# A change to a kernel

A Trainium2 kernel in Tile. Each change is traced through the code before it is run; then its result is given, and at the end why.

## The inputs

The reference program's inputs, by name, type and shape:

~~~text
x: float32 [4096, 256]
adj: float32 [4096, 4096]
L0_gnn_W: float32 [256, 256]
L0_gnn_b: float32 [256]
L0_gnn_a: float32 [8, 64]
L1_gnn_weight: float32 [256, 256]
L1_gnn_bias: float32 [256]
L2_gnn_W1: float32 [64, 256]
L2_gnn_W2: float32 [64, 64]
L2_gnn_W3: float32 [64, 256]
L2_gnn_U1: float32 [2, 256, 256]
L2_gnn_U2: float32 [2, 256, 256]
L2_gnn_ln_g: float32 [256]
L2_gnn_ln_b: float32 [256]
L3_gnn_W: float32 [512, 256]
L3_gnn_b: float32 [256]
~~~

## The kernel

This version passes the check below. Parts that the changes do not touch are left out, as marked.

~~~python
import math
from contextlib import ExitStack
import concourse.bass as bass
import concourse.tile as tile
from concourse import mybir
from concourse._compat import with_exitstack
from concourse.masks import make_identity
F32 = mybir.dt.float32
I32 = mybir.dt.int32
F32R = mybir.dt.float32r
BF16 = mybir.dt.bfloat16
FP8 = mybir.dt.float8e4
# ... lines 13 to 18 left out
PSUM = bass.MemoryType.PSUM
DRAM = bass.MemoryType.DRAM
P = 128
# ... lines 22 to 30 left out
TOPS = 40
# ... lines 32 to 36 left out
class Net:
# ... lines 38 to 40 left out
        self.N, self.D = self.x.shape
        self.NB = self.N // P
        assert self.D == 256 and self.N % 1024 == 0 and self.N <= 4096
        self.rows = lambda a: a.rearrange("(b p) d -> p b d", p=P)
    def constants(self):
        nc = self.nc
        pool = self.ctx.enter_context(self.tc.tile_pool(name="const", bufs=1))
        self.ident = pool.tile([P, P], F32, name="ident")
# ... lines 49 to 67 left out
    def layernorm(self, pool, dst, src, engine=None):
# ... lines 69 to 72 left out
    def transposed(self, psum, pool, src, name, bufs=2, out=None):
        nc = self.nc
        n = src.shape[1]
        if out is None:
            out = pool.tile([P, 2, n * P], F32, name=name, bufs=bufs)
        for c in range(2):
            ps = psum.tile([P, 512], F32, name="ps_tp")
            for q in range(n):
                nc.tensor.transpose(ps[:, q * P:(q + 1) * P], src[:, q, c * P:(c + 1) * P], self.ident)
            nc.scalar.copy(out[:, c, :], ps[:, :n * P])
        return out
# ... lines 84 to 92 left out
    def split(self, dst, src):
        self.nc.scalar.copy(dst[:, 0, :], src)
        self.nc.vector.tensor_sub(dst[:, 1, :], src, dst[:, 0, :].bitcast(F32))
    def open_x(self):
        pool = self.ctx.enter_context(self.tc.tile_pool(name="x", bufs=1, side="right"))
        self.X = pool.tile([P, self.NB, self.D], F32, name="X")
    def open_split(self):
        pool = self.ctx.enter_context(self.tc.tile_pool(name="split", bufs=1))
        self.XD = pool.tile([P, self.NB, 2, self.D], F32R, name="XD")
# ... lines 102 to 107 stand in the diff
        self.IT = min(1024, N)
        self.nad = pool.tile([N // self.IT, P, NB, self.IT], U8, name="nad")
        self.adjs = pool.tile([self.NB, P, self.NB, P], F32, name="adjs")
    def keep(self, pool, a, b, g, G=8):
        nc = self.nc
        to = self.adjs[b, :, g * G:(g + 1) * G, :]
        k = b - g * G
        if not 0 <= k < G:
            nc.sync.dma_start(to, a.bitcast(F32))
            return
        own = pool.tile([P, P], F32R, name="adj_own")
        nc.gpsimd.tensor_add(own, a[:, k, :].bitcast(F32), self.ident)
        nc.sync.dma_start(to[:, k, :], own.bitcast(F32))
        for part in (slice(0, k), slice(k + 1, G)):
            if part.start < part.stop:
                nc.sync.dma_start(to[:, part, :], a[:, part, :].bitcast(F32))
    def adj_product(self, pool, ps, b, rhs, bufs=3, G=4):
# ... lines 125 to 140 left out
    def adj_pieces(self, pool, nas, b, G=8):
        nc = self.nc
        at = b * P % self.IT
        if at == 0:
            nas[:] = self.bytes_of(pool, b)
        pieces = []
# ... lines 147 to 155 left out
    def layer0(self):
        nc, tc, NB, D, N = self.nc, self.tc, self.NB, self.D, self.N
        H, C = 8, 32
        C1 = C + 1
        IT = min(1024, N)
        Q = IT // P
        keep = self.ctx.enter_context(tc.tile_pool(name="l0k", bufs=1, space=DRAM))
        self.fits = keep.tile([1, 1], I32, name="fits")
        with ExitStack() as ctx:
            pool = ctx.enter_context(tc.tile_pool(name="l0", bufs=1))
            dram = ctx.enter_context(tc.tile_pool(name="l0d", bufs=1, space=DRAM))
# ... lines 167 to 182 left out
            X, xr = self.X, self.rows(self.x)
            gp = ctx.enter_context(tc.tile_pool(name="l0gm", bufs=1))
            work = ctx.enter_context(tc.tile_pool(name="l0w", bufs=2))
            psum = ctx.enter_context(tc.tile_pool(name="l0ps", bufs=2, space=PSUM))
# ... lines 187 to 262 left out
        with self.tc.If(self.nc.values_load(self.fits, min_val=0, max_val=1) == 0):
            self.general0()
    def factors0(self, wp, ps, both, nlc, fac):
        nc, NB = self.nc, self.NB
# ... lines 267 to 272 left out
        pt = ps.tile([P, 512], F32, name="ps_tp")
# ... lines 274 to 302 left out
    def sums0(self, both, nlc, fac, lpd, nad, zd, gmd, then):
        nc, tc, NB, D, N = self.nc, self.tc, self.NB, self.D, self.N
        H, C = 8, 32
        C1 = C + 1
        W = H * C1
        IT = min(1024, N)
        with ExitStack() as ctx:
            wp = ctx.enter_context(tc.tile_pool(name="l0a", bufs=1))
            work = ctx.enter_context(tc.tile_pool(name="l0aw", bufs=2))
            pre = ctx.enter_context(ExitStack())
            ps = pre.enter_context(tc.tile_pool(name="l0aps", bufs=1, space=PSUM))
# ... lines 314 to 329 left out
            src = wp.tile([P, NB, 2, 2, W], F32R, name="src")
# ... lines 331 to 346 left out
                xT = work.tile([P, 2, 2 * P], F32, name="xT")
# ... lines 348 to 388 left out
            psz = ctx.enter_context(tc.tile_pool(name="l0apz", bufs=4, space=PSUM))
# ... lines 390 to 405 left out
            G = 4
            for b in range(0, NB, 2):
                it, i = divmod(b * P, IT)
                pz = [psz.tile([P, 2, 512], F32, name="pz") for _ in range(2)]
# ... lines 410 to 440 left out
    def general0(self):
        nc, tc, NB, D, X = self.nc, self.tc, self.NB, self.D, self.X
        H, C = 8, 32
        C1 = C + 1
        IT = 512
        Q = IT // P
        G = min(8, NB)
        with ExitStack() as ctx:
# ... lines 449 to 457 left out
            with ExitStack() as pre:
                wp = pre.enter_context(tc.tile_pool(name="l0pre", bufs=1))
                ps = pre.enter_context(tc.tile_pool(name="l0ps", bufs=2, space=PSUM))
# ... lines 461 to 487 left out
            ep = ctx.enter_context(tc.tile_pool(name="l0e", bufs=2))
            ps_bc = ctx.enter_context(tc.tile_pool(name="l0bc", bufs=2, space=PSUM))
            ps_o = ctx.enter_context(tc.tile_pool(name="l0o", bufs=2, space=PSUM))
            ps_t = ctx.enter_context(tc.tile_pool(name="l0t", bufs=1, space=PSUM))
            ps_z = ctx.enter_context(tc.tile_pool(name="l0z", bufs=1, space=PSUM))
            with tc.For_i(0, NB, Q) as i0:
# ... lines 494 to 503 left out
                for q in range(Q):
                    pz = ps_z.tile([P, 512], F32, name="pz")
# ... lines 506 to 513 left out
                def largest(h):
# ... lines 515 to 522 left out
                    pt = ps_t.tile([P, 512], F32, name="pt")
# ... lines 524 to 544 left out
                def attend(h, bc, e0):
                    po = ps_o.tile([C1, IT], F32, name="po")
                    for g in range(NB // 2):
                        e1 = ep.tile([P, 2, IT], F32, name="e1", bufs=3)
                        e2 = ep.tile([P, 2, IT], F32, name="e2", bufs=2)
# ... lines 550 to 564 left out
                    pt = ps_t.tile([P, 512], F32, name="pt")
# ... lines 566 to 575 left out
                ahead = largest(0)
                for h in range(H):
                    now, ahead = ahead, (largest(h + 1) if h + 1 < H else None)
                    attend(h, *now)
                xs = X[:, bass.ds(i0, Q), :]
# ... lines 581 to 587 left out
    def layer1(self):
        nc, tc, NB, D, X = self.nc, self.tc, self.NB, self.D, self.X
        with self.ctx1 as ctx:
            pool, w1, bias, dg = self.pool1, self.weight1, self.bias1, self.diagr
            work = ctx.enter_context(tc.tile_pool(name="l1w", bufs=2))
            psum = ctx.enter_context(tc.tile_pool(name="l1ps", bufs=2, space=PSUM))
            XD = self.XD
            for g in range(NB // 4):
                xT = self.transposed(psum, work, X[:, 4 * g:4 * g + 4, :], "xT")
                for q in range(4):
# ... lines 598 to 601 left out
                    self.split(XD[:, 4 * g + q], ps[:, :D])
            pd = psum.tile([P, 512], F32, name="ps_sup")
            for jc in range(NB):
                nc.tensor.matmul(pd, dg[:, jc:jc + 1].to_broadcast([P, P]), XD[:, jc].rearrange("p s d -> p (s d)"),
                                 start=(jc == 0), stop=(jc == NB - 1))
            row = pool.tile([P, D], F32, name="row1")
            nc.vector.tensor_add(row, pd[:, :D], bias)
            nc.vector.tensor_add(row, row, pd[:, D:])
            nas = []
            ahead = self.adj_pieces(work, nas, 0)
            for b in range(NB):
                ps = psum.tile([P, 512], F32, name="ps_adj")
                now, ahead = ahead, None
                for g, a in enumerate(now):
                    self.keep(work, a, b, g)
                    for k in range(8):
                        jc = g * 8 + k
                        nc.tensor.matmul(ps, a[:, k, :], XD[:, jc].rearrange("p s d -> p (s d)"),
                                         start=(jc == 0), stop=(jc == NB - 1))
                if b + 1 < NB:
                    ahead = self.adj_pieces(work, nas, b + 1)
                xb = X[:, b:b + 1, :]
                nc.vector.tensor_add(xb[:, 0], xb[:, 0], ps[:, :D])
# ... lines 625 to 630 stand in the diff
        HALF = N // 2
        with ExitStack() as ctx:
            pool = ctx.enter_context(tc.tile_pool(name="l2", bufs=1))
            work = ctx.enter_context(tc.tile_pool(name="l2w", bufs=2))
            psum = ctx.enter_context(tc.tile_pool(name="l2ps", bufs=2, space=PSUM))
            ps1 = ctx.enter_context(tc.tile_pool(name="l2ps1", bufs=1, space=PSUM))
            dram = ctx.enter_context(tc.tile_pool(name="l2d", bufs=1, space=DRAM))
            xo = self.xo
            wt = pool.tile([P, 2, 2, D], F32, name="wt")
            wkq = pool.tile([P, 2, 2, A], F32, name="wkq")
            es = [pool.tile([P, 4096], F32, name=f"e{i}") for i in range(3)]
            pre = es[0]
# ... lines 643 to 648 left out
            for c in range(2):
                pt = psum.tile([P, 512], F32, name="ps_tp")
                nc.tensor.transpose(pt[:A, :P], aw1[:, c, :], self.ident)
                nc.scalar.copy(w1[:, c, :], pt[:A, :P])
            for c in range(2):
                pt = psum.tile([P, 512], F32, name="ps_tp")
# ... lines 655 to 657 left out
            affine = pool.tile([P, D], F32, name="affine")
# ... lines 659 to 666 left out
            kT = pool.tile([P, N], F32R, name="kT")
            consts = [math.log(math.sqrt(2 * math.pi) / N), *QUANTILE, -FEW, 0.5 * N, 14.0, 0.75, 0.5, 400.0, CENTRAL[1]]
# ... lines 669 to 677 left out
            above = pool.tile([P, NB], F32, name="above")
            cuts = pool.tile([P, NB], F32, name="cuts")
            hids = pool.tile([P, NB], F32, name="hids")
            ties = pool.tile([P, NB], F32, name="ties")
            M = N // 256
            T = N // 512
# ... lines 684 to 722 stand in the diff
                    for q in range(4):
                        nc.tensor.transpose(pr[:, q * A:(q + 1) * A], qs[:A, g * 512 + q * P:g * 512 + (q + 1) * P],
                                            self.ident[:A, :A])
                    nc.vector.tensor_copy(kr[:, 4 * g:4 * g + 4, :A],
# ... lines 727 to 733 stand in the diff
                nc.vector.tensor_copy(sums[:, 0], pm[A:A + 1, :A])
                nc.vector.tensor_scalar_mul(sums[:, 1], sums[:, 0], -1.0 / N / N)
                pc = psum.tile([P, 512], F32, name="ps_tp")
                nc.tensor.matmul(pc[:, :2 * A + 1], id2.rearrange("p s m -> p (s m)"), mom1, start=True, stop=True)
                nc.vector.tensor_copy(mom, pc[:, :2 * A + 1])
                for c in range(N // 1024):
                    cols = slice(c * 1024, (c + 1) * 1024)
                    kc = qs[:A, cols]
                    nc.vector.tensor_scalar(kc, kc, mom[:A, 2 * A:], None, op0=ALU.subtract)
                    nc.scalar.copy(kT[:A, cols], kc)
                    nc.vector.tensor_sub(kT[A:, cols], kc, kT[:A, cols].bitcast(F32))
                pc = psum.tile([P, 512], F32, name="ps_tp")
                nc.tensor.matmul(pc[:A, :A], sums[:, 0], sums[:, 1], start=True, stop=True)
                nc.vector.tensor_add(mom1[:, A:2 * A], mom1[:, A:2 * A], pc[:A, :A])
# ... lines 748 to 754 stand in the diff
                    for q in range(4):
                        b = 4 * g + q
                        nc.tensor.matmul(pg[:, q * P:(q + 1) * P], qs[A:, b * P:(b + 1) * P], mom[A:, :P],
                                         start=True, stop=True)
                    pg = pg.rearrange("p (q m) -> p q m", q=4)
                    t = qg[:, g % 4 * 256:g % 4 * 256 + 256].rearrange("p (q m) -> p q m", q=4)
                    nc.scalar.copy(t, pg[:, :, :A])
                    nc.vector.tensor_mul(t, t, pg[:, :, A:])
                    nc.vector.tensor_reduce(hvar[:, 4 * g:4 * g + 4], t, AX.X, ALU.add)
# ... lines 764 to 775 left out
            def product(q, out, **exp):
                e2 = out.rearrange("p (c n) -> p c n", n=1024)
                for c in range(HALF // 512):
                    pl = psum.tile([P, 2, 512], F32, name="ps_logit", bufs=2)
# ... lines 780 to 783 left out
                    to = e2[:, c]
# ... lines 785 to 808 left out
            def guessed(step, b):
                above = ABOVE[step]
                e = es[b % 3][:, :N]
                Z = Zs[:, b:b + 1]
# ... lines 813 to 854 left out
                if b < 2:
                    for k in range(4):
                        rest(k)
                    junk = work.tile([P, N], BF16, name="v", bufs=1)
                    nc.vector.scalar_tensor_tensor(junk, e, c1, e, op0=ALU.is_ge, op1=ALU.mult, accum_out=S1)
                else:
                    fs = small("fs", 4)
                    for s in range(2):
                        for i, f in ((0, AF.Relu), (2, AF.Sign)):
# ... lines 864 to 867 left out
                            yield
# ... lines 869 to 874 left out
                fma(c2, S1, ri, w)
                if step == 0:
                    return c2, low, far, thr
                c, gw, sq, lows = (small(n, bufs=2) for n in ("c3", "gw", "sq", "lows"))
# ... lines 879 to 884 stand in the diff
                nc.scalar.mul(gw, gw, ic)
                nc.scalar.activation(sq, gw, AF.Square)
                nc.scalar.mul(gw, gw, ic)
                fma(sq, sq, 1.0, cs[:, 11:12])
                nc.scalar.mul(sq, sq, ri)
                nc.scalar.mul(lows, c, 0.3)
                return c, lows, far, thr, S1, gw, sq
            def nucleus(step, b, c, low, far, thr, S1=None, gw=None, sq=None):
                e = es[b % 3][:, :N]
                Z = Zs[:, b:b + 1]
# ... lines 895 to 940 left out
                kept = small("kept", TOPS, 1)
                nc.vector.tensor_scalar(kept, bef[:, :TOPS], thr, None, op0=ALU.is_lt)
                nc.vector.scalar_tensor_tensor(tmp, top, cut, kept, op0=ALU.is_equal, op1=ALU.mult, accum_out=K)
                r = small("inv", bufs=3)
                nc.vector.tensor_mul(tmp, kept, bef[:, 1:])
                nc.vector.tensor_reduce(r, tmp, AX.X, ALU.max)
                nc.vector.scalar_tensor_tensor(r, Z, 1e-12, r, op0=ALU.mult, op1=ALU.max)
# ... lines 948 to 951 left out
                nc.vector.tensor_reduce(nxt, tmp, AX.X, ALU.min)
                nc.vector.tensor_tensor(nxt, nxt, hi, ALU.min)
                nc.vector.tensor_scalar(rest, cand, cut, None, op0=ALU.is_equal)
                with nc.allow_low_precision(reason="counts up to 16"):
                    nc.vector.tensor_reduce(tin[:, b, :], rest.rearrange("p (j k) -> p j k", k=16), AX.X, ALU.add)
                nc.vector.tensor_tensor_scan(tto[:, b, :], ones.to_broadcast([P, T]), tin[:, b, :], 0.0,
                                             op0=ALU.mult, op1=ALU.add)
                edge = small("edge", T)
                nc.vector.tensor_scalar(edge, tto[:, b, :], K, nxt, op0=ALU.is_gt, op1=ALU.mult)
                nc.vector.tensor_scalar(edge, edge, cut, None, op0=ALU.max)
                yield
                for j in range(T):
# ... lines 964 to 973 stand in the diff
                            if step == 1:
                                xb = whole(diffused(b, whole(diffusion(step, b)), base(step, b)))
# ... lines 976 to 984 stand in the diff
                nc.vector.tensor_scalar(tmp, Zs, 1e30, None, op0=ALU.is_lt)
                nc.vector.scalar_tensor_tensor(ok, Zs, 1e-20, tmp, op0=ALU.is_gt, op1=ALU.mult)
                nc.vector.scalar_tensor_tensor(ok, cuts, 0.0, ok, op0=ALU.is_gt, op1=ALU.mult)
                nc.vector.tensor_tensor(tmp, hids, cuts, ALU.is_lt)
                nc.vector.tensor_mul(ok, ok, tmp)
                nc.vector.tensor_scalar_mul(tmp, Zs, TOP_P)
                nc.vector.tensor_tensor(tmp, above, tmp, ALU.is_lt)
                nc.vector.tensor_mul(ok, ok, tmp)
                nc.vector.tensor_sub(tto, tto, ties.unsqueeze(2).to_broadcast([P, NB, T]))
                nc.vector.tensor_sub(tin, tto, tin)
                flat = lambda t: t.rearrange("p b m -> p (b m)")
                nc.vector.tensor_scalar(flat(tto), flat(tto), 0.0, None, op0=ALU.is_gt)
                nc.vector.scalar_tensor_tensor(flat(tto), flat(tin), 0.0, flat(tto), op0=ALU.is_lt, op1=ALU.mult)
                nc.vector.tensor_reduce(tmp, tto, AX.X, ALU.max)
                nc.vector.scalar_tensor_tensor(ok, tmp, 0.0, ok, op0=ALU.is_equal, op1=ALU.mult)
                pt = psum.tile([P, 512], F32, name="ps_tp")
                nc.tensor.transpose(pt[:NB, :P], ok, self.ident)
                each = work.tile([NB, 1], F32, name="each", bufs=1)
                nc.vector.tensor_reduce(each, pt[:NB, :P], AX.X, ALU.min)
                pt = psum.tile([P, 512], F32, name="ps_tp")
                nc.tensor.transpose(pt[:1, :NB], each, self.ident[:NB, :NB])
                row = work.tile([1, NB + 1], I32, name="row", bufs=1)
                nc.vector.tensor_copy(row[:, :NB], pt[:1, :NB])
                nc.vector.tensor_reduce(row[:, NB:], pt[:1, :NB], AX.X, ALU.min)
                nc.sync.dma_start(rowd, row)
                return rowd
            def exact_scores(b, e=None):
                q = work.tile([P, 2, P], F32R, name="q", bufs=2)
                nc.sync.dma_start(q.bitcast(F32), qd[:, :, bass.ds(b * P, P)])
                if e is None:
                    e = es[(NB - 2) % 3][:, :N]
                whole(product(q, e))
                nb = work.tile([P, 1], F32, name="nb", bufs=1)
                nc.vector.tensor_reduce(nb, e, AX.X, ALU.max)
                nc.vector.tensor_scalar(nb, nb, -1.0, LOG_LIFT, op0=ALU.mult, op1=ALU.add)
                Z = work.tile([P, 1], F32, name="Z", bufs=1)
                nc.scalar.activation(e, e, AF.Exp, bias=nb, accum_out=Z)
                return e, Z
            def exact_nucleus(e, Z):
                CH = 1024
                thr = work.tile([P, 1], F32, name="thr", bufs=1)
                nc.vector.tensor_scalar_mul(thr, Z, TOP_P)
                junk = work.tile([P, N], BF16, name="v", bufs=1)
                t, cand = start[:, 0:1], start[:, 1:2]
                for bit in range(FREE_BITS - 1, -1, -1):
                    S = work.tile([P, 1], F32, name="S", bufs=1)
                    nc.vector.scalar_tensor_tensor(junk, e, cand.bitcast(F32), e, op0=ALU.is_ge, op1=ALU.mult,
                                                   accum_out=S)
                    ok = work.tile([P, 1], I32, name="ok", bufs=1)
                    nc.vector.tensor_tensor(ok, S, thr, ALU.is_ge)
                    t2 = work.tile([P, 1], I32, name="t2", bufs=3)
                    nc.vector.scalar_tensor_tensor(t2, ok, bit, t, op0=ALU.logical_shift_left, op1=ALU.bitwise_or)
                    t = t2
                    if bit:
                        cand = work.tile([P, 1], I32, name="candb")
                        nc.vector.tensor_single_scalar(cand, t, 1 << (bit - 1), op=ALU.bitwise_or)
                tf = t.bitcast(F32)
                S = work.tile([P, 1], F32, name="S", bufs=1)
                nc.vector.scalar_tensor_tensor(junk, e, tf, e, op0=ALU.is_gt, op1=ALU.mult, accum_out=S)
                lim = work.tile([P, 2], F32, name="lim", bufs=1)
                nc.vector.reciprocal(lim[:, 1:2], tf)
                nc.vector.tensor_sub(lim[:, 0:1], thr, S)
                nc.vector.tensor_mul(lim[:, 0:1], lim[:, 0:1], lim[:, 1:2])
                nc.vector.tensor_scalar_mul(lim[:, 1:2], tf, -1.0)
                sums = work.tile([P, N // CH], F32, name="sums", bufs=1)
                before = -1.0
                for c in range(N // CH):
                    ec = e[:, c * CH:(c + 1) * CH]
                    two = work.tile([P, 2, CH], F32, name="v", bufs=1)
                    eq, cnt = two[:, 0, :], two[:, 1, :]
                    nc.vector.tensor_scalar(eq, ec, tf, None, op0=ALU.is_equal)
                    nc.vector.tensor_tensor_scan(cnt, ones.to_broadcast([P, CH]), eq, before, op0=ALU.mult, op1=ALU.add)
                    last = work.tile([P, 1], F32, name="last", bufs=1)
                    nc.vector.tensor_copy(last, cnt[:, CH - 1:CH])
                    before = last
                    nc.vector.scalar_tensor_tensor(eq, cnt, lim[:, 0:1], eq, op0=ALU.is_ge, op1=ALU.mult)
                    nc.vector.scalar_tensor_tensor(ec, ec, tf, ec, op0=ALU.is_ge, op1=ALU.mult)
                    nc.vector.scalar_tensor_tensor(ec, eq, lim[:, 1:2], ec, op0=ALU.mult, op1=ALU.add,
                                                   accum_out=sums[:, c:c + 1])
                r = work.tile([P, 1], F32, name="r", bufs=1)
                nc.vector.tensor_reduce(r, sums, AX.X, ALU.add)
                nc.vector.scalar_tensor_tensor(r, Z, 1e-12, r, op0=ALU.mult, op1=ALU.max)
                nc.vector.reciprocal(r, r)
                return r
            def turn(e, g):
                pt = psum.tile([P, 512], F32, name="ps_tp")
                for k in range(4):
                    jc = 4 * g + k
                    nc.tensor.transpose(pt[:, k * P:(k + 1) * P], e[:, jc * P:(jc + 1) * P], self.ident)
                aT = work.tile([P, 512], F32, name="aT", bufs=2)
                nc.scalar.copy(aT, pt)
                return aT
            def gather(pa, aT, g):
                for k in range(4):
                    jc = 4 * g + k
                    nc.tensor.matmul(pa[:, :D], aT[:, k * P:(k + 1) * P], X[:, jc, :],
                                     start=(jc == 0), stop=(jc == NB - 1))
            def attention(e):
                pa = ps1.tile([P, 512], F32, name="ps_a")
                for g in range(NB // 4):
                    gather(pa, turn(e, g), g)
                return pa
            def diffusion(step, b):
                pr = ps1.tile([P, 512], F32, name="ps_r")
                yield from self.adj_product(work, pr, b, lambda jc: XD[:, jc])
                return pr
# ... lines 1091 to 1099 stand in the diff
                nc.scalar.mul(dif, pr[:, D:], rdeg[:, at(b)])
                nc.vector.scalar_tensor_tensor(dif, pr[:, :D], rdeg[:, at(b)], dif, op0=ALU.mult, op1=ALU.add)
                yield
# ... lines 1103 to 1109 stand in the diff
                yield
                nc.scalar.dma_start(xfd[b], part.bitcast(F32))
            def result(steps):
                try:
                    next(steps)
                except StopIteration as end:
                    return end.value
            def whole(steps):
                while True:
                    try:
                        next(steps)
                    except StopIteration as end:
                        return end.value
            def turned(src, ps):
                for c in range(2):
                    nc.tensor.transpose(ps[:, c * P:(c + 1) * P], src[:, c * P:(c + 1) * P], self.ident)
                xT = work.tile([P, 2, P], F32, name="xT")
                nc.scalar.copy(xT.rearrange("p c i -> p (c i)"), ps[:, :2 * P])
                return xT
            def weighted(xT, pz):
                for c in range(2):
                    nc.tensor.matmul(pz, xT[:, c, :], wt[:, c].rearrange("p k m -> p (k m)"),
                                     start=(c == 0), stop=(c == 1))
# ... lines 1133 to 1161 stand in the diff
                nc.gpsimd.tensor_mul(hb, hb, affine)
                nc.gpsimd.tensor_add(hb, hb, xb[:, 1])
                yield
                self.layernorm(work, h, h, nc.gpsimd)
                yield
# ... lines 1167 to 1211 stand in the diff
                        edge = nucleus(step, b + 1, *guess)
                        if ahead:
                            score, guessing = scores(b + 2, q), guessed(step, b + 2)
                        beside = diffusion(step, b + 1)
                        close, kept = None, None
                        for s in range(8):
                            if s == 0:
                                if b:
                                    if step == 0:
                                        store(b - 1, pa, rs.pop(b - 1))
                                    else:
                                        close = closing(b - 1, pa, rs.pop(b - 1), bases.pop(b - 1))
                                        next(close)
                                difs = diffused(b, pr, xb)
                                next(difs)
                                pa = ps1.tile([P, 512], F32, name="ps_a")
                            if s < 2 and ahead:
                                next(score)
                                next(score)
                                if s == 1:
                                    next(score, None)
                            if step == 1 and b - 2 in done:
                                if s == 2:
                                    pl = psum.tile([P, 2, 512], F32, name="ps_logit", bufs=2)
                                    xT = turned(done[b - 2][:, 0], pl[:, 0])
                                elif s == 3:
                                    pz = weighted(xT, pl[:, 1])
                            for _ in range(pieces[s]):
                                next(beside)
# ... lines 1241 to 1246 stand in the diff
                                    done[b - 1] = v
                            if step == 0:
                                if s == 2:
# ... lines 1250 to 1263 stand in the diff
                            if s < 6:
                                v = result(edge)
                                if v is not None:
                                    rs[b + 1] = v
                            if s < 6:
# ... lines 1269 to 1295 stand in the diff
        G = 8
        with ExitStack() as ctx:
            pool = ctx.enter_context(tc.tile_pool(name="l3", bufs=1))
            work = ctx.enter_context(tc.tile_pool(name="l3w", bufs=2))
            psum = ctx.enter_context(tc.tile_pool(name="l3ps", bufs=4, space=PSUM))
# ... lines 1301 to 1304 left out
            out = self.rows(self.out)
            nas = []
            def product(ps, a, jc):
                nc.tensor.matmul(ps, a[jc // G][:, jc % G, :], self.XD[:, jc].rearrange("p s d -> p (s d)"),
                                 start=(jc == 0), stop=(jc == NB - 1))
            def products(b):
                ps = psum.tile([P, 512], F32, name="ps_adj")
                a = pieces.pop(b)
# ... lines 1313 to 1315 left out
            def close(b, ps, a, done=False):
                if not done:
# ... lines 1318 to 1330 left out
            pieces = {b: self.adj_pieces(work, nas, b) for b in range(2)}
# ... lines 1332 to 1389 left out
~~~

## The check

Each version is built for the chip and then run in the instruction-level simulator with its race detector on. The run must end, and the outputs must be finite and agree with the reference within bounds. A version can fail by a data race, a semaphore race, a deadlock, NaN or inf, wrong values, a read of memory that it has not written, or a refusal by the build. The simulator fills memory that was never written with NaN and refuses most reads of bytes that still belong to an earlier tile. Tile gives a tile its slot at its first write; tiles of one tag take their slots in the order in which the code first writes them, while other ready work may be reordered; a deadlock over slots is found when the kernel is built. The race detector takes semaphore waits and drains, with what follows from them, as order. Queue order serves between TensorE's matmuls and transposes, except in the row-tile case below; on another engine it does not order a compute instruction's write after an earlier compute instruction's read, whatever the distance. It also counts as data races, when nothing orders them, two engines on one PSUM bank and 32-partition quadrant, reads included; two matmuls from different row tiles of one tiling mode into one bank and quadrant; and two Pool instructions in which different Q7 cores both read or both write the same 16 partitions, the cores being counted from each operand's start partition. A wait on an engine's compute instruction covers its earlier compute instructions. Most reads of SBUF or PSUM bytes last written under another tensor's name are refused, padding included.

## Change 1, to the kernel above

~~~diff
--- before.py
+++ after.py
@@ -102,6 +102,7 @@
     def out_space(self):
         pool = self.ctx.enter_context(self.tc.tile_pool(name="xos", bufs=1, space=DRAM))
         self.xo = pool.tile([self.NB, P, 2, self.D], F32, name="xo")
+        self.xd = pool.tile([self.NB, P, 2, self.D], F32, name="xd")
     def adj_space(self):
         N, NB = self.N, self.NB
         pool = self.ctx.enter_context(self.tc.tile_pool(name="adjs", bufs=1, space=DRAM))
@@ -625,6 +626,7 @@
                 nc.vector.tensor_add(xb[:, 0], xb[:, 0], ps[:, D:])
                 nc.vector.tensor_add(xb[:, 0], xb[:, 0], row)
                 self.layernorm(work, xb, xb)
+                nc.gpsimd.dma_start(self.xd[b, :, 0, :], xb[:, 0])
     def layer2(self):
         nc, tc, NB, D, X, N = self.nc, self.tc, self.NB, self.D, self.X, self.N
         A = 64
@@ -684,39 +686,46 @@
             tin = pool.tile([P, NB, T], BF16, name="tin")
             tto = pool.tile([P, NB, T], BF16, name="tto")
             qd = dram.tile([P, 2, N], F32, name="qd")
-            xd = dram.tile([NB, P, 2, D], F32, name="xd")
+            xd = self.xd
             pd = dram.tile([NB, P, D], F32, name="pd")
             xad = dram.tile([NB, P, D], F32, name="xad")
             xfd = dram.tile([NB, P, 2, D], F32, name="xfd")
+            xtd = dram.tile([NB, P, 2, D], F32, name="xtd")
             rowd = dram.tile([1, NB + 1], I32, name="rowd")
             XD = self.XD
-            for b in range(NB):
-                nc.scalar.dma_start(xd[b, :, 0, :], X[:, b, :])
             def at(b):
                 return bass.ds(b, 1)
-            def keys(src):
-                ws, qg, qs = es
+            def held(src, b, n):
+                return src[:, b:b + n, :].rearrange("p q (c m) -> p q c m", c=2)
+            def keys(src, hold):
+                ws, _, qs = es
                 kr = ws[:, 0:NB * (A + 1)].rearrange("p (b m) -> p b m", m=A + 1)
                 kept = work.tile([P, 2048], F32, name="v", bufs=1)
                 mom = kept[:, :2 * A + 1]
                 mom1 = kept[:A, 136:265]
                 id2 = kept[:A, 272:400].rearrange("p (s m) -> p s m", s=2)
                 sums = kept[A:A + 1, 400:528].rearrange("p (s m) -> p s m", s=2)
+                qps = [t[A:, c:c + 1024].rearrange("p (s m) -> p s m", s=2) for t, c in ((kept, 1024), (ws, 3072))]
                 for s in range(2):
                     nc.vector.tensor_copy(id2[:, s, :], self.ident[:A, :A])
                 nc.vector.tensor_copy(mom1[:, :A], self.ident[:A, :A])
                 nc.vector.memset(kr[:, :, A:A + 1], 1.0)
                 for g in range(NB // 4):
-                    xT = qg[:, g % 2 * 1024:g % 2 * 1024 + 1024].rearrange("p (c m) -> p c m", c=2)
-                    self.transposed(psum, work, src[:, 4 * g:4 * g + 4, :], None, out=xT)
+                    yield
+                    xT = held(hold, 4 * g, 4)
+                    pl = psum.tile([P, 2, 512], F32, name="ps_logit", bufs=2)
+                    for c in range(2):
+                        for q in range(4):
+                            nc.tensor.transpose(pl[:, c, q * P:(q + 1) * P], src[:, 4 * g + q, c * P:(c + 1) * P], self.ident)
+                    nc.scalar.copy(xT.rearrange("p q c m -> p c q m"), pl.rearrange("p c (q m) -> p c q m", q=4))
                     cols = slice(g * 512, (g + 1) * 512)
                     pk = psum.tile([P, 512], F32, name="ps_tp")
                     for c in range(2):
-                        nc.tensor.matmul(pk, wkq[:, c].rearrange("p t m -> p (t m)"), xT[:, c, :],
+                        nc.tensor.matmul(pk, wkq[:, c].rearrange("p t m -> p (t m)"), xT[:, :, c, :],
                                          start=(c == 0), stop=(c == 1))
                     nc.vector.tensor_copy(qs[:A, cols], pk[:A, :])
                     nc.scalar.copy(qs[A:, cols], pk[A:, :])
-                    qp = qg[A:, 2048 + g % 2 * 1024:2048 + g % 2 * 1024 + 1024].rearrange("p (s m) -> p s m", s=2)
+                    qp = qps[g % 2]
                     nc.scalar.copy(qp[:, 0].bitcast(F32R), pk[A:, :])
                     nc.vector.tensor_sub(qp[:, 1].bitcast(F32R), qs[A:, cols], qp[:, 0])
                     pr = psum.tile([P, 512], F32, name="ps_tp")
@@ -727,7 +736,7 @@
                                           pr[:, :4 * A].rearrange("p (q m) -> p q m", q=4))
                     for t in range(2):
                         nc.sync.dma_start(qd[t * A:(t + 1) * A, :, cols], qp)
-                pm = ps1.tile([P, 512], F32, name="ps_a")
+                pm = ps1.tile([P, 512], F32, name="ps_r")
                 for b in range(NB):
                     nc.tensor.matmul(pm[:A + 1, :A + 1], kr[:, b, :], kr[:, b, :], start=(b == 0), stop=(b == NB - 1))
                 nc.vector.tensor_scalar_mul(mom1[:, A:], pm[:A, :A + 1], 1.0 / N)
@@ -748,7 +757,7 @@
                 pc = psum.tile([P, 512], F32, name="ps_tp")
                 nc.tensor.matmul(pc[:, :A], id2.rearrange("p s m -> p (s m)"), mom1[:, A:2 * A], start=True, stop=True)
                 nc.vector.tensor_copy(mom[:, A:2 * A], pc[:, :A])
-                return mom, qs, qg
+                return mom, qs, es[1]
             def spreads(step, mom, qs, qg):
                 for g in range(NB // 4):
                     pg = psum.tile([P, 512], F32, name="ps_tp")
@@ -879,6 +888,7 @@
                 ic = small("ic")
                 fma(c, low, -1.0, c2, AF.Relu)
                 fma(c, c, 1.0, low)
+                yield
                 nc.scalar.activation(ic, c, AF.Ln)
                 nc.scalar.activation(ic, ic, AF.Exp, scale=-1.0)
                 fma(gw, S1, 1.0, nthr)
@@ -964,10 +974,16 @@
                     ec = e[:, j * 512:(j + 1) * 512]
                     nc.vector.scalar_tensor_tensor(ec, ec, edge[:, j:j + 1], ec, op0=ALU.is_ge, op1=ALU.mult)
                 return r
-            def mend(step, e, r):
-                row = settled()
+            def reload(src, a, b):
+                for k in range(a, b, 4):
+                    to = min(k + 4, b)
+                    nc.sync.dma_start(XD[:, k:to].bitcast(F32), src[k:to].rearrange("b p s d -> p b s d"))
+            def mend(step, row, e, r, h=None):
+                n = NB - 1 - step
                 with tc.If(nc.values_load(row[:, NB:], min_val=0, max_val=1) == 0):
-                    with tc.For_i(0, NB - 1, 1) as b:
+                    if step == 1:
+                        reload(xfd, 0, NB)
+                    with tc.For_i(0, n, 1) as b:
                         with tc.If(nc.values_load(row[:, at(b)], min_val=0, max_val=1) == 0):
                             e2, Z = exact_scores(b)
                             r2 = exact_nucleus(e2, Z)
@@ -976,9 +992,16 @@
                                 finish(b, whole(closing(b, attention(e2), r2, xb)))
                             else:
                                 store(b, attention(e2), r2)
+                    if step == 1:
+                        with tc.If(nc.values_load(row[:, n:NB - 1], min_val=0, max_val=1) == 0):
+                            e2, Z = exact_scores(n)
+                            r2 = exact_nucleus(e2, Z)
+                            nc.scalar.mul(h[:, 0], attention(e2)[:, :D], r2)
                     with tc.If(nc.values_load(row[:, NB - 1:NB], min_val=0, max_val=1) == 0):
                         e2, Z = exact_scores(NB - 1, e)
                         nc.vector.tensor_copy(r, exact_nucleus(e2, Z))
+                    if step == 1:
+                        reload(xtd, 0, HELD)
             def settled():
                 ok = work.tile([P, NB], F32, name="okay", bufs=1)
                 tmp = work.tile([P, NB], F32, name="okt", bufs=1)
@@ -1091,9 +1114,9 @@
             def base(step, b):
                 xb = work.tile([P, 2, D], F32, name="xb", bufs=2)
                 if step == 0:
-                    nc.sync.dma_start(xb[:, 0], pd[b])
+                    nc.scalar.dma_start(xb[:, 0], pd[b])
                 else:
-                    nc.sync.dma_start(xb, xd[at(b)].rearrange("o p s d -> (o p) s d"))
+                    nc.scalar.dma_start(xb, xd[at(b)].rearrange("o p s d -> (o p) s d"))
                 return xb
             def diffused(b, pr, xb):
                 dif = work.tile([P, D], F32, name="dif", bufs=1)
@@ -1103,7 +1126,7 @@
                 nc.gpsimd.tensor_add(xb[:, 0], xb[:, 0], dif)
                 return xb
             def keep(b, xb):
-                part = work.tile([P, 2, D], F32R, name="part", bufs=1)
+                part = work.tile([P, 2, D], F32, name="part", bufs=1).bitcast(F32R)
                 nc.scalar.copy(part[:, 0], xb[:, 0])
                 yield
                 nc.vector.tensor_sub(part[:, 1], xb[:, 0], part[:, 0].bitcast(F32))
@@ -1133,29 +1156,40 @@
                 return pz
             def bank():
                 return psum.tile([P, 512], F32, name="ps_tp")
-            def project(step, b):
-                pz = weighted(turned(X[:, b, :], bank()), bank())
+            def project(step, b, hold):
+                two = slice(b, b + 2)
+                rows = lambda t: t.rearrange("b p d -> p b d")
+                pl = psum.tile([P, 2, 512], F32, name="ps_logit", bufs=2)
+                for q in range(2):
+                    xT = held(hold, b + q, 1)
+                    for c in range(2):
+                        nc.tensor.matmul(pl[:, q, :], xT[:, 0, c, :], wt[:, c].rearrange("p k m -> p (k m)"),
+                                         start=(c == 0), stop=(c == 1))
                 xb = work.tile([P, 2, D], F32, name="xb", bufs=2)
                 if step == 0:
-                    self.split(XD[:, b], pz[:, :D])
-                    nc.scalar.copy(xb[:, 0], pz[:, D:])
-                    nc.scalar.dma_start(pd[b], xb[:, 0])
-                    nc.gpsimd.tensor_add(xb[:, 1], X[:, b, :], affine)
-                    nc.scalar.dma_start(xd[b, :, 1, :], xb[:, 1])
+                    nc.scalar.copy(XD[:, two, 0, :], pl[:, :, :D])
+                    nc.scalar.copy(xb, pl[:, :, D:])
+                    nc.vector.tensor_sub(XD[:, two, 1, :], pl[:, :, :D], XD[:, two, 0, :].bitcast(F32))
+                    nc.scalar.dma_start(rows(pd[two]), xb)
+                    xs = work.tile([P, 2, D], F32, name="part", bufs=1)
+                    nc.gpsimd.tensor_add(xs, X[:, two, :], affine.unsqueeze(1).to_broadcast([P, 2, D]))
+                    nc.gpsimd.dma_start(rows(xd[two, :, 1, :]), xs)
                 else:
-                    nc.sync.dma_start(xb[:, 1], xd[b, :, 0, :])
-                    nc.scalar.copy(X[:, b, :], pz[:, :D])
-                    nc.scalar.copy(xb[:, 0], pz[:, D:])
-                    nc.gpsimd.tensor_add(xb[:, 0], xb[:, 0], xb[:, 1])
-                    nc.scalar.dma_start(xd[b, :, 0, :], xb[:, 0])
+                    nc.sync.dma_start(xb, rows(xd[two, :, 0, :]))
+                    nc.scalar.copy(X[:, two, :], pl[:, :, :D])
+                    nc.vector.tensor_add(xb, xb, pl[:, :, D:])
+                    nc.scalar.dma_start(rows(xd[two, :, 0, :]), xb)
             def store(b, pa, r):
                 h = work.tile([P, 1, D], F32, name="h", bufs=3)
                 nc.scalar.mul(h[:, 0], pa[:, :D], r)
                 nc.scalar.dma_start(xad[at(b)].rearrange("o p d -> (o p) d"), h[:, 0])
-            def closing(b, pa, r, xb):
+            def closing(b, pa, r, xb, hand=None):
                 h = work.tile([P, 1, D], F32, name="h", bufs=3)
                 hb = h[:, 0]
                 nc.scalar.mul(hb, pa[:, :D], r)
+                if hand:
+                    hand(h)
+                    yield
                 nc.gpsimd.tensor_add(hb, hb, xb[:, 0])
                 yield
                 self.layernorm(work, h, h, nc.gpsimd)
@@ -1167,45 +1201,48 @@
                 nc.scalar.dma_start(xo[at(b), :, 0].rearrange("o p d -> (o p) d"), hb)
                 return h
             def ahead3(b, h, pz, last=False):
-                if last:
-                    self.split(XD[:, b], pz[:, D:])
-                else:
-                    part = work.tile([P, 2, D], F32R, name="part", bufs=1)
-                    self.split(part, pz[:, D:])
+                part = XD[:, b] if last else work.tile([P, 2, D], F32, name="part", bufs=1).bitcast(F32R)
+                nc.scalar.copy(part[:, 0], pz[:, D:])
                 nc.scalar.copy(h[:, 0], pz[:, :D])
+                nc.vector.tensor_sub(part[:, 1], pz[:, D:], part[:, 0].bitcast(F32))
                 yield
                 if not last:
-                    nc.scalar.dma_start(xfd[at(b)].rearrange("o p s d -> (o p) s d"), part.bitcast(F32))
+                    nc.scalar.dma_start(xtd[at(b)].rearrange("o p s d -> (o p) s d"), part.bitcast(F32))
                 nc.scalar.dma_start(xo[at(b), :, 1].rearrange("o p d -> (o p) d"), h[:, 0])
             def finish(b, h, last=False):
                 whole(ahead3(b, h, weighted(turned(h[:, 0], bank()), bank()), last))
-            for step in range(2):
-                if step == 1:
-                    for b in range(0, NB, 4):
-                        nc.sync.dma_start(X[:, b:b + 4, :], xad[b:b + 4].rearrange("b p d -> p b d"))
+            HELD = NB // 2
+            def weights(step):
                 ut = (self.u1t, self.u2t)[step]
                 for i in range(2):
                     nc.scalar.dma_start(wt[:, :, i], ut[1 - i].rearrange("(c p) m -> p c m", p=P))
                 nc.scalar.dma_start(affine, row_broadcast((self.ln_b, self.ln_g)[step], D))
+            weights(0)
+            for step in range(2):
+                hold = X if step else XD[:, :, 0, :].bitcast(F32)
                 nc.scalar.preload_act_table_set("natural_log_exp_and_others")
-                found = keys(X)
+                if step == 0:
+                    found = keys(X, hold)
+                found = whole(found)
                 whole(scores(0, queries(0)))
                 spreads(step, *found)
                 guess = whole(guessed(step, 0))
                 rs = {0: whole(nucleus(step, 0, *guess))}
-                for b in range(NB):
+                for b in range(0, NB, 2):
                     if b == NB // 4:
                         whole(scores(1, queries(1)))
                         guess = whole(guessed(step, 1))
-                    project(step, b)
-                if step == 1:
+                    project(step, b, hold)
+                if step == 0:
+                    weights(1)
+                else:
                     for k in range(2):
                         nc.scalar.dma_start(wt[:, :, k], self.w3[k * D:(k + 1) * D].rearrange("(c p) m -> p c m", p=P))
                 pr = whole(diffusion(step, 0))
                 aTs = [turn(es[0], g) for g in range(2)]
                 q, xb = queries(2), base(step, 0)
                 bases, pa, done = {}, None, {}
-                pieces = (0, 0, 2, 1, 2, 1, 2, 0) if step == 0 else (0, 0, 2, 1, 2, 2, 1, 0)
+                pieces = (0, 0, 2, 1, 2, 1, 2, 0) if step == 0 else (0, 0, 2, 1, 1, 2, 1, 1)
                 with tc.manual_schedule(engines={ET.PE, ET.Activation, ET.DVE, ET.Pool}):
                     for b in range(NB - 1):
                         ahead = b + 2 < NB
@@ -1241,6 +1278,9 @@
                             gather(pa, aTs.pop(0), s)
                             if s == 0:
                                 bases[b] = result(difs)
+                            if s == 3 and step == 1 and b - 2 in done:
+                                kept = ahead3(b - 2, done.pop(b - 2), pz)
+                                next(kept)
                             if s in (1, 3, 7) and close:
                                 v = result(close)
                                 if s == 7:
@@ -1250,14 +1290,11 @@
                                     kept = keep(b, bases.pop(b))
                                 if s in (2, 4, 6):
                                     result(kept)
-                            if s == 3 and step == 1 and b - 2 in done:
-                                kept = ahead3(b - 2, done.pop(b - 2), pz)
-                                next(kept)
                             if s == 6 and step == 1 and kept:
                                 whole(kept)
                             if s == 2 and ahead and b + 3 < NB:
                                 q = queries(b + 3)
-                            if s == 4:
+                            if s == 6:
                                 xb = base(step, b + 1)
                             if s >= 2 and ahead:
                                 guess = result(guessing)
@@ -1269,27 +1306,49 @@
                                 aTs.append(turn(es[b % 3], s + 2))
                             elif b + 2 < NB:
                                 aTs.append(turn(es[(b + 1) % 3], s - 6))
+                        if ahead and guess is None:
+                            guess = result(guessing)
                         pr = result(beside)
+                    row = settled()
                 b = NB - 1
                 r = rs.pop(b)
+                reload((xfd, xtd)[step], 0, HELD)
                 if step == 0:
                     store(b - 1, pa, rs.pop(b - 1))
+                    h = None
                 else:
-                    done[b - 1] = whole(closing(b - 1, pa, rs.pop(b - 1), bases.pop(b - 1)))
-                    for k in (b - 2, b - 1):
-                        finish(k, done.pop(k))
+                    hand = []
+                    close = closing(b - 1, pa, rs.pop(b - 1), bases.pop(b - 1), hand.append)
+                    next(close)
+                    h, = hand
+                    finish(b - 2, done.pop(b - 2))
                 xb = whole(diffused(b, pr, xb))
                 if step == 0:
                     whole(keep(b, xb))
-                mend(step, es[b % 3][:, :N], r)
-                n = NB - step
-                for k in range(0, n, 4):
-                    to = min(k + 4, n)
-                    nc.sync.dma_start(XD[:, k:to].bitcast(F32), xfd[k:to].rearrange("b p s d -> p b s d"))
-                pa = attention(es[b % 3])
+                mend(step, row, es[b % 3][:, :N], r, h)
+                pa = ps1.tile([P, 512], F32, name="ps_a")
+                aTs = [turn(es[b % 3], 0)]
                 if step == 0:
-                    store(b, pa, r)
+                    found = keys(X, X)
+                    next(found)
                 else:
+                    reload(xtd, HELD, NB - 2)
+                for g in range(8):
+                    if g < 7:
+                        aTs.append(turn(es[b % 3], g + 1))
+                    gather(pa, aTs.pop(0), g)
+                    if step == 0:
+                        to = min(4 * g + 4, NB - 1)
+                        nc.sync.dma_start(X[:, 4 * g:to, :], xad[4 * g:to].rearrange("b p d -> p b d"))
+                        if g > 1:
+                            next(found)
+                    elif g == 4:
+                        finish(b - 1, whole(close))
+                if step == 0:
+                    nc.scalar.mul(X[:, b, :], pa[:, :D], r)
+                    reload(xfd, HELD, NB)
+                else:
+                    reload(xtd, NB - 2, NB - 1)
                     finish(b, whole(closing(b, pa, r, xb)), True)
     def layer3(self):
         nc, tc, NB, D = self.nc, self.tc, self.NB, self.D
~~~

### Trace

1. Hunks in order.
 - `out_space`: new DRAM tile `self.xd` [NB,P,2,D].
 - layer1: a Pool DMA writes `xd[b,:,0,:]` per block.
 - layer2 head: `xd` becomes `self.xd`; new DRAM `xtd`; the loop loading `xd` from `X` goes.
 - `keys`: becomes a generator with `hold`; `xT` sits in `hold`, PSUM in `ps_logit`, `qp` in `kept`/`ws`, `pm` in `ps_r`.
 - `guessed`: one more yield.
 - `mend`: takes `row` and `h`; new `reload`; loop bound NB-1-step.
 - `base`: loads on the scalar queue. `keep`: `part` is F32, bitcast.
 - `project`: two blocks per call, through `ps_logit`, tags `xb` and `part`.
 - `closing`: optional `hand` with a yield. `ahead3`: writes `xtd`.
 - Step loop: `weights`, `hold`, pieces, `base` at s==6, `settled()` moved, a rewritten tail in which the attention of the last block overlaps the next `keys`.

2. Size. `for g in range(8)` and the older `for s in range(8)` calling `gather(pa, aTs.pop(0), s)` agree with NB//4 = 8, so NB = 32, HELD = 16, T = 8.

3. Is `xd` written before it is read? Half 0 is written in layer1 for each b, half 1 in `project` at step 0 (`rows(xd[two, :, 1, :])`). `base` reads both halves only at step 1. `project` at step 1 reads half 0 and writes it back. Every byte has its writer under the name `xd`.

4. `keys` at step 0: `hold` is `XD[:, :, 0, :]` seen as F32. First trip g=0: blocks 0..3 of `X` are transposed into `pl[:, c, q*128...]`, copied to `XD[:, 0:4, 0, :]`, then read as `xT[:, :, c, :]`, 4x128 elements at a step of 512. g=7 covers blocks 28..31. `project(0)` multiplies `held(hold, 0, 1)` and `held(hold, 1, 1)`, then writes `XD[:, 0:2, 0, :]`: those same blocks, after their reads. The layer1 contents of `XD` are no longer needed, since step 0 diffusion reads what `project` wrote. Each half of `pl` is 2 KiB, one bank, so each matmul stays in a bank.

5. `qps`: `kept[A:, 1024:2048]` and `ws[A:, 3072:4096]`. `kr` takes `ws` columns 0..32*65 = 2080, and `kept` uses up to 528 otherwise. No overlap. `qg = es[1]` is only returned, then filled by `spreads`.

6. Step 0 tail: does the overlapped `keys` spoil the last block? b=31 uses `es[31 % 3] = es[1]`; `keys` uses `es[0]` and `es[2]`. The first `next(found)` stops at the yield before group 0. At g, `gather` reads `X[:, 4g..4g+3]` and then the DMA overwrites them from `xad`; the six `next` calls at g=2..7 do groups 0..5. At g=7, `to = min(32, 31)`, so block 31 is left for `nc.scalar.mul(X[:, b, :], ...)`, issued before `whole(found)` does groups 6 and 7. `pm` in `ps_r` leaves `pa` alone. This closes.

7. `XD` refills. Step 0: `reload(xfd, 0, 16)` and later `(16, 32)`. Step 1: in the loop `ahead3(b - 2)` reaches b-2 = 28; `finish(b - 2)` in the tail does 29, `finish(b - 1)` at g==4 does 30, and the last call writes `XD[:, 31]` directly. `reload(xtd, 16, 30)` and `(30, 31)` follow their writers. `xfd` survives step 1 because `ahead3` writes `xtd`, so `reload(xfd, 0, NB)` in `mend` restores the diffusion operand. Values are consistent.

8. `base` moved from s==4 to s==6. Tag `xb` has `bufs=2`. At iteration b, `xb(b)` lives on as `bases[b]` (`diffused` ends in `return xb`) and `xb(b-1)` is read by `closing(b-1)`. Its `xb[:, 0]` add comes with the first `next(close)` at s==0 and its `xb[:, 1]` add before the following yields, stepped at s = 1, 3, 7. The add at line 1135 precedes the second `layernorm`, so it is emitted by s==3. `xb(b+1)` at s==6 therefore takes the slot of `xb(b-1)`. Two live tiles at a time.

9. Which `xb` tiles are live at the step 1 tail? After the loop (last b = 30), `bases[30]` is `xb(30)`, and the `base(step, 31)` issued at b=30, s==6 is `xb(31)`. Two slots, two tiles.
 - `close = closing(b - 1, pa, rs.pop(b - 1), bases.pop(b - 1), hand.append)` followed by `next(close)` runs only `nc.scalar.mul(hb, pa[:, :D], r)`, `hand(h)`, and the new `yield`. The reads `tensor_add(hb, hb, xb[:, 0])` and `tensor_add(hb, hb, xb[:, 1])` of `xb(30)` are not yet issued.
 - `xb = whole(diffused(b, pr, xb))` keeps `xb(31)` for the final `closing(b, pa, r, xb)`.
 - `mend(step, row, ..., h)` comes next.
 - `whole(close)` comes at g==4, after `mend`.

10. Does `mend` ask for an `xb`? Its loop body holds `if step == 1: xb = whole(diffused(b, whole(diffusion(step, b)), base(step, b)))`. `base` calls `work.tile([P, 2, D], F32, name="xb", bufs=2)` and writes it by DMA: a third tile of the tag. Python traces this body whatever `row` holds at run time, so the slot is needed at build.

11. Can either slot come free first? `xb(30)` is released after its last reader, the add in `whole(close)`. That add also reads `hb`, which `mend` may rewrite: `nc.scalar.mul(h[:, 0], attention(e2)[:, :D], r2)` inside the If for row n = 30. The add therefore depends on a block after the For_i whose body needs the slot, and cannot be scheduled ahead of it. `xb(31)` is released after the final `closing`, which needs the attention `pa` formed after `mend`. Each release waits on `mend`, and `mend` waits on a release.

12. Did the replaced code avoid this? It ran `done[b - 1] = whole(closing(...))` before `mend`, which emitted both reads of `xb(30)` and left one slot for `mend`. The new split of `closing` removes that release. No printed line raises `bufs` for `xb` or gives `base` in `mend` another tag.

13. Same question for `h`, `bufs=3`: `h(30)` is held, `h(29)` ends with `finish(b - 2)`, and `mend` needs one. It fits. For `ps_a`: the `pa` of block 30 was read by the first `next(close)`, so `attention(e2)` in `mend` gets its bank. For `part`: users end within their calls. Only `xb` is short.

14. Remaining places. The extra yield in `guessed` is met by `if ahead and guess is None`. The `pieces` of step 1 sum to 0+0+2+1+1+2+1+1 = 8, as before. `gpsimd` operands in `project` are in SBUF; the PSUM reads there are on scalar and vector, as the Trainium skill's PSUM page requires. Whether the builder accepts the 4x128 moving operand against a flat 512 output is not shown by a printed line.

15. Weighing: data flow through `xd`, `xtd`, `xfd`, `X` and `XD` closes. The certain fault is three live `xb` tiles over two slots in the step 1 `mend`, with both releases behind that block. The forecast is a deadlock over slots found while the kernel is built.

Verdict before the run: it deadlocks (chance of passing: 8 in 100).

### Result

The version deadlocked.

~~~text
DeadlockException: Deadlock detected!
Tile xb_45169 (needed by I-44792, BassTileConditionalBlock from kernel.py::983) is waiting for a slot of tag 'xb' (without tag= or offset=, a tile's tag is its name) of pool 'l2w' (bufs=2); all of that tag's slots are held by xb_44425, xb_44714.
If the tiles on a line above must be live at the same time, raise bufs= for their tag or give some of them another tag.
  line 1445, in kernel: with tile.TileContext(nc) as tc:
~~~

## Trying a fix

Steps 9 to 12 found this fault. The holders `xb_44425` and `xb_44714` match the step 1 tiles of blocks 30 and 31; `xb_45169` is the one that `base` asks for in `mend`. Tag `part` has the same 2 KiB size and is free there until `ahead3`, so `mend` can borrow it.

~~~diff
--- before.py
+++ after.py
@@ -989,5 +989,5 @@
                             r2 = exact_nucleus(e2, Z)
                             if step == 1:
-                                xb = whole(diffused(b, whole(diffusion(step, b)), base(step, b)))
+                                xb = whole(diffused(b, whole(diffusion(step, b)), base(step, b, "part", 1)))
                                 finish(b, whole(closing(b, attention(e2), r2, xb)))
                             else:
@@ -1112,6 +1112,6 @@
                 yield from self.adj_product(work, pr, b, lambda jc: XD[:, jc])
                 return pr
-            def base(step, b):
-                xb = work.tile([P, 2, D], F32, name="xb", bufs=2)
+            def base(step, b, name="xb", bufs=2):
+                xb = work.tile([P, 2, D], F32, name=name, bufs=bufs)
                 if step == 0:
                     nc.scalar.dma_start(xb[:, 0], pd[b])
~~~

`finish(b - 2)` ends the earlier use of `part` before `mend`. Inside the body, `closing` reads the borrowed tile for the last time before `ahead3` first writes its own `part`, so one slot serves both in turn. No space is added, which `bufs=3` would have needed. What remains is a fault hidden behind the deadlock: a race in the overlapped tail, a wrong value, or a left-out user of `part`. A pass is more likely than not. Chance of passing: 77 in 100.

The patched version was refused by the build.

~~~text
DOES NOT COMPILE: [INTERNAL_ERROR] [NCC_INLA001] Unhandled exception with message: === BIR verification failed ===
Reason: Instruction output is consumed by FP32r matmult I-20295 but is not rounded to FP32r
Instruction: I-22381
Opcode: TensorCopy
Instruction Source: (TensorCopy: I-22381)Source Kernel "kernel:"File "kernel.py",line 720
Output index: 0
Argument AP:
Access Pattern: [[16384,128],[128,2],[512,4],[1,128]]
Offset: 0
Memory Location: {XD_19967}@SB<0,17440>(128x65536)#Internal DebugInfo: <XD_19967||[128, 32, 2, 256]>
[cut]
~~~

### A second try, on top of the first

The deadlock is gone; a fault that it hid now shows. At step 0 `hold` is `XD[:, :, 0, :].bitcast(F32)`, and in `keys` the `nc.scalar.copy` from `pl` writes it as F32. The refused pattern fits: partition step 16384 = 32 * 2 * 256, then 2 halves at step 128, 4 blocks at 512, 128 elements, offset 0: blocks 0 to 3. `XD` feeds FP32r matmuls, so the build wants a compute write there rounded. Trace item 4 counted only lifetimes. Rounding would alter the held values, which F32 matmuls read. A repair must keep them exact. `reload` fills `XD` by DMA under `bitcast(F32)`, a form the passing kernel already builds. At step 0 `es[1]` is free until `spreads`, so it can stage each group. Step 1 holds in `X`, which no printed FP32r matmul reads.

~~~diff
--- before.py
+++ after.py
@@ -714,4 +714,7 @@
                     yield
                     xT = held(hold, 4 * g, 4)
+                    if hold is not src:
+                        staged = es[1].rearrange("p (q m) -> p q m", m=D)[:, g % 4 * 4:g % 4 * 4 + 4, :]
+                        xT = held(staged, 0, 4)
                     pl = psum.tile([P, 2, 512], F32, name="ps_logit", bufs=2)
                     for c in range(2):
@@ -719,4 +722,6 @@
                             nc.tensor.transpose(pl[:, c, q * P:(q + 1) * P], src[:, 4 * g + q, c * P:(c + 1) * P], self.ident)
                     nc.scalar.copy(xT.rearrange("p q c m -> p c q m"), pl.rearrange("p c (q m) -> p c q m", q=4))
+                    if hold is not src:
+                        nc.sync.dma_start(hold[:, 4 * g:4 * g + 4, :], staged)
                     cols = slice(g * 512, (g + 1) * 512)
                     pk = psum.tile([P, 512], F32, name="ps_tp")
~~~

The compute write now lands in `es[1]`, and only a DMA carries the bits into `XD`, unrounded as before. `es[1]` holds 16 blocks, so four groups fit and Tile orders their reuse and the later `spreads`. The overlapped `keys(X, X)` skips the staging, so block 31 keeps its `es[1]`. The risks are that the verifier also follows an SBUF-to-SBUF DMA, and that the simulator, not yet reached, finds a race or a wrong value elsewhere in the change. Chance of passing: 70 in 100.

The patched version passed the check.

The patched version passed, but was not run on a chip. The second run shows the deadlock cured by the borrowed `part` slot; the third, that staging in `es[1]` ends the refusal. The staging rounds nothing: the same F32 bits still reach `XD`, now by a DMA, which the verifier accepts. `project` writes over them before the step 0 diffusion reads `XD`, so by the printed code no FP32r matmul meets them in either form, and this patch satisfies the build's rule without changing a value. It gives up writing `hold` directly at step 0, for a copy plus a DMA. The deadlock message names no blocks, so 30 and 31 rest on the code. "Trace item 4 counted only lifetimes" is false: it also checked `pl`'s banks.

## Why change 1 failed

By the check's rule a tile gets its slot at its first write, and by the message a conditional block waits as one unit for the slots that its body needs. Before the change `whole(closing(...))` ended before `mend`, so one `xb` slot could come free.

The second rule is the build's, as the message puts it for this `TensorCopy`: its output, in memory that an FP32r matmul consumes, must be rounded to FP32r. The message does not say where the consuming matmul stands, but its number, I-20295, is below that of the refused copy, I-22381. That fits the printed FP32r matmuls of layer1, which come before the copy in the code. Disjoint lifetimes, which the verifier would have to follow, did not excuse the write. Before the change `keys` made `xT` a view of `qg`, which was `es[1]`, and the printed compute writes to `XD` went through its own F32R type.

On a chip. The build stops while the instructions are being ordered, so no program exists and nothing reaches a chip.

The trace in hindsight. The forecast was right about the first fault. Steps 9 to 11 decided it, and their count holds.

It missed the refusal that the deadlock hid. Step 4 takes the F32 view of `XD` as sound because its old contents are no longer needed, and step 15 calls the `xb` tiles the certain fault without asking what type of write `XD` accepts.

Step 8 has one false number: "The add at line 1135" is at 1163, since 1134 to 1161 stand in the diff and `tensor_mul(hb, hb, affine)` follows at 1162. Its conclusion, two live tiles in the loop, holds.

Step 14's doubt about the 4x128 moving operand is settled for that shape: the patched version keeps the matmul line and passed, though its blocks now lie 256 elements apart, in `es[1]` or `X`, and not 512 as in `XD`. Step 13's "Only `xb` is short" fits the patched version, which leaves the `bufs` of `h`, `ps_a` and `part` unchanged.

To carry over. When a generator that reads a pooled tile is paused across a conditional block, count the live tiles of that tag over the block, including those its body allocates even if it never runs, and, if they exceed the tag's `bufs`, check that enough releases do not depend on the block. When a buffer is borrowed under another type, check what the build asks of every write to it, as well as whether its old contents are dead.
